# A change to a kernel

A Trainium2 kernel in raw Bass. Each change is traced through the code before it is run; then its result is given, and at the end why.

## The inputs

The reference program's inputs, by name, type and shape:

~~~text
x: float32 [32, 128, 2048]
itok_B_1_7: int32 [32]
itok_B_1_14: int32 [32]
L0_cond_weight: float32 [2048, 2048]
L0_cond_bias: float32 [2048]
L0_cond_lora_a_weights: float32 [8, 16, 2048]
L0_cond_lora_b_weights: float32 [8, 2048, 16]
L0_cond_scaling_factors: float32 [8]
L1_cond_weight: float32 [16, 2048, 2048]
~~~

## The kernel

This version passes the check below. Parts that the changes do not touch are left out, as marked.

~~~python
from contextlib import ExitStack
import concourse.bass as bass
from concourse import mybir
F32 = mybir.dt.float32
F32R = mybir.dt.float32r
I32 = mybir.dt.int32
ALU = mybir.AluOpType
P = 128
NB = 32
T = 16
HT = 8
G = 4
NG = 4
NQ = 8
NA = 8
RANK = 16
NW = 16
C1 = 4
PART = (1, 0, 3, 2)
NU = 8
K = 7
LORA_K = (2, 3, 5, 6)
LATE_K = (2, 5, 6)
NRAW = 8
# ... lines 25 to 47 stand in the diff
                if k in LATE_K:
# ... lines 49 to 56 stand in the diff
                for u in range(NU):
                    for j in range(3):
                        blocks.append(("S", g, h, kc, u, j))
                        if held:
# ... lines 61 to 67 stand in the diff
        g, k, o = index
        if g and k in (1, 4, 5, 6):
            return [("scratch", k, o)]
        return [[("w0", o, 0)],
                [("w0", o, 0), ("w0", o + HT, 0), ("w0", o + HT, 1)],
                [("w0", o, 1)],
                [("w0", o + HT, 1)],
# ... lines 75 to 97 stand in the diff
        return [("w1",) + index]
    return []
def saved(kind, index):
    return (kind == "W" and index[0] == 0 and index[1] in (1, 4, 5, 6)) or (kind == "X" and index[1] == 1)
def pool_steps(kind, index):
    if kind == "W":
        g, k, o = index
        steps = []
        if g == 0:
            steps = {1: ["sub"], 4: ["sub"], 5: ["sub"], 6: ["add"]}.get(k, [])
        if k in (0, 3) or (g == 0 and k in (4, 6)):
# ... lines 109 to 122 stand in the diff
    for b in blocks:
        ts.append(now)
# ... lines 125 to 131 stand in the diff
        if b[0] == "S" and slots[n - 1][0] != "S":
            last[NWS:] = [at[bs_done[i], b[1], LORA_K[2 + i], HT - 1] for i in range(2)]
        count = 0 if n and (b[0] == "S") != (slots[n - 1][0] == "S") else count
        slot_of[b] = count % (NS if b[0] == "S" else NWS)
        prior_of[b] = last[slot_of[b]]
        last[slot_of[b]] = at[b[:5] + (2,)] if b[0] == "S" and b[5] == 1 else at[b]
        count += 1
    def half_of(g, k):
        return (g + k) % 2
    def unit_of(g, s):
# ... lines 142 to 148 stand in the diff
    def y_done(g, h, u):
        if h == 1:
            return at["S", g, 0, C1 - 1, u, 2]
        return at["W", g, 6 if u >= 4 else 5, HT - 1]
    splits = []
    for n, b in enumerate(slots):
        free = te[prior_of[b]] if prior_of[b] is not None else -100.0
        key = max(free + 0.2, ts[at[b]] - LEAD[b[0]])
        splits.append(((-100.0, -38.5)[n] if n < 2 else key, ts[at[b]], b[0], b[1:]))
# ... lines 158 to 164 stand in the diff
                    splits += [(-42.0 + b, need, "XH", (0, b)), (-38.0 + b, need, "XH", (1, b))]
                    continue
                key = free + 0.3 + (need - free) * (b + 0.2) / 4.6
                splits.append((key, need, "X", (g, k, b)))
        for h in range(2):
            for u in range(NU):
                free, need = te[y_done(g, h, u)], ts[at["S", g, h, 0, u, 0]]
                if h == 1:
                    key = free + 3.0
                elif u < 4:
                    key = free + 4.0 + 9.0 * u
                else:
                    key = free + 1.5 + 3.0 * (u - 4)
                splits.append((key, need, "Y", (g, h, u)))
        for i, k in enumerate(LORA_K):
            for q in range(2):
# ... lines 181 to 214 stand in the diff
    dadd_no = {number["W", 0, 1, o]: o + 1 for o in range(HT)}
    def tile_done(g, k, o, part=0):
        return at["LB" if k in (2, 5) or (k == 6 and part) else "W", g, k, o]
    evictions = sorted((te[tile_done(g, k, o, part)], part, (g, k, o, part)) for g in range(NG) for k in range(1, K)
                       for o in range(HT) for part in range(2 if k in (4, 6) else 1))
    ev_no = {what: i + 1 for i, (_, _, what) in enumerate(evictions)}
    def out_no(g, h, kc, b):
        return ((g * 2 + h) * C1 + kc) * G + b
    with ExitStack() as ctx:
        def sb(name, shape, dt=F32):
            return ctx.enter_context(nc.sbuf_tensor(name, shape, dt))
        def sem(name):
            return ctx.enter_context(nc.semaphore(name))
        ops = sb("ops", [P, 2 * HT, 2, 512], F32R)
        cb = sb("cb", [P, 4, HT, 512])
        ws = sb("ws", [P, NS, 2, 1024], F32R)
        raw = sb("raw", [P, NRAW, 1024])
        lows = sb("lows", [P, G * P], F32R)
        ost = sb("ost", [P, NOST, 512])
        eye_s = sb("eye_s", [P, P])
        bias_s = sb("bias_s", [P, T])
# ... lines 236 to 244 stand in the diff
        ids_f = first[0:NB, 384:384 + IDS]
        row_f, index_row = ids_f[:, 0:NB + 1], ids_f[:, NB + 1:2 * NB + 2]
        index_col, id14_col = ids_f[:, 2 * NB + 1:2 * NB + 2], ids_f[:, NB:NB + 1]
        id7_col = ids_f[:, 2 * NB + 2:2 * NB + 3]
# ... lines 249 to 251 left out
        base, pair, key = (first[0:NB, c:c + NB + 1] for c in (704, 740, 776))
        below, put, ones = (first[0:NB, c:c + NB] for c in (812, 844, 876))
        rank, odd_i = first[0:NB, 908:909], first[0:NB, 912:912 + NB + 1].bitcast(I32)
        bank = [ctx.enter_context(nc.psum_tensor(f"acc{i}", [P, 512], F32)) for i in range(8)]
        acca = bank[7]
        s_const = sem("s_const")
        s_eye = sem("s_eye")
        s_ids = sem("s_ids")
        s_ones = sem("s_ones")
        s_key = sem("s_key")
        s_count = sem("s_count")
        s_put = sem("s_put")
        s_order = sem("s_order")
# ... lines 265 to 270 stand in the diff
        s_hi = sem("s_hi")
        s_lo = sem("s_lo")
        s_mm = sem("s_mm")
        s_ev0 = sem("s_ev0")
        s_v = sem("s_v")
        s_low = sem("s_low")
        s_ev1 = sem("s_ev1")
        s_out = [sem(f"s_out{i}") for i in range(NOST)]
# ... lines 279 to 290 stand in the diff
            if b[0] in ("W", "LB"):
# ... lines 292 to 297 stand in the diff
        for n, (key_, _, kind, index) in enumerate(splits):
            scalar_tasks.append((key_, n, "hi", index))
# ... lines 300 to 309 stand in the diff
                    for part in range(2 if k in (4, 6) else 1):
                        vector_tasks.append((te[tile_done(g, k, o, part)] + 0.5, part, "ev0", (g, k, o, part)))
            for h in range(2):
                for kc in range(C1):
# ... lines 314 to 318 left out
        scalar_tasks.sort(key=lambda t: t[:2])
        vector_tasks.sort(key=lambda t: t[:2])
        stores.sort()
        def load_order(eng, what, q, first=0, last=G):
            top = (NB, NW, NA, 2)[what]
            lo, hi = (G * q + first, G * q + last) if what < 3 else (q, q + 1)
            _, values = nc.values_load_multi_w_load_instructions(
                order_i[0:1, what, lo:hi], engines=[eng.engine], min_val=0, max_val=top - 1)
            return values
        def load_flags(eng, what, top):
            _, values = nc.values_load_multi_w_load_instructions(
                order_i[0:1, what, 0:NQ], engines=[eng.engine], min_val=0, max_val=top)
# ... lines 331 to 338 stand in the diff
            registers = {}
            def order(q, what):
                if (what, q) not in registers:
                    registers.pop((what, q - 4 if what == 0 else q - 2), None)
                    registers[what, q] = load_order(eng, what, q)
                return registers[what, q]
            eng.dma_start(ids_i, ids).then_inc(s_ids, 16)
            eng.dma_start(eye_s[:], eye).then_inc(s_eye, 16)
            def store(i, where):
                g, h, kc, b = where
                batch = order(2 * g + h, 0)[b]
                eng.wait_ge(s_ev1, i + 1)
                eng.dma_start(out[bass.ds(batch, 1), :, PART[kc] * 512:PART[kc] * 512 + 512].rearrange("a p n -> (a p) n"),
                              ost[:, i % NOST, :]).then_inc(s_out[i % NOST], 16)
            def save(n):
                kind, index = splits[n][2:4]
                r, _ = saves[n]
                if n in dadd_no:
                    eng.wait_ge(s_dadd, dadd_no[n])
                else:
                    eng.wait_ge(s_pool, pool_no[n, len(pool_steps(kind, index)) - 1])
                dst = w0_sums[sum_of[index[1]], index[2]] if kind == "W" else x_sums[index[0], index[2]]
                eng.dma_start(dst, raw[:, place[r], :]).then_inc(s_save[place[r]], 16)
            stored, waiting, ordered, batches = 0, [], False, []
            for r in range(len(place)):
                n, i, what = split_of[r]
                while waiting and raws[waiting[0]][-1][0] + SAVE_AFTER <= r:
                    save(waiting.pop(0))
                if prior[r] is not None:
                    m, j, _ = split_of[prior[r]]
                    while stored < len(stores) and stores[stored][0] <= splits[m][0]:
# ... lines 370 to 377 stand in the diff
                        else:
                            eng.wait_ge(s_pool, pool_no[m, j])
                    else:
                        eng.wait_ge(s_lo, m + 1)
                        if m in saves:
                            eng.wait_ge(s_save[place[r]], saves[m][1])
# ... lines 384 to 393 stand in the diff
                        eng.dma_start(raw[:, second, :], w0[1, 0]).then_inc(s_raw[second], 16)
                elif what[0] == "scratch":
# ... lines 396 to 419 stand in the diff
                    for b in range(2):
                        src = bt[bass.ds(order(2 * g + h, 2)[2 * q + b], 1), :, oh * 1024:(oh + 1) * 1024]
                        eng.dma_start(dst[RANK * b:RANK * (b + 1)], src.rearrange("a r n -> (a r) n"))\
                            .then_inc(done, 16)
                else:
                    _, g, h, kc, u, j = what
                    q = 2 * g + h
# ... lines 427 to 445 stand in the diff
                steps = pool_steps(kind, index)
                if kind == "X" and index == (0, 1, 0):
                    eng.wait_ge(s_lo, x_split(0, 0) + 1)
# ... lines 449 to 454 stand in the diff
                                r = raws[n][i + j][0]
                                eng.wait_ge(s_raw[place[r]], landed[r])
                        if i:
                            eng.wait_ge(s_pool, pool_no[n, i - 1])
                        a, b = raw_tile(n, i), raw_tile(n, i + 1)
                        eng.tensor_tensor(b, b, a, ALU.subtract if step == "sub" else ALU.add).then_inc(s_pool, 1)
# ... lines 461 to 463 left out
                    if i:
                        eng.wait_ge(s_pool, pool_no[n, i - 1])
                    else:
                        eng.wait_ge(s_raw[place[r]], landed[r])
# ... lines 468 to 475 stand in the diff
                            v = t[:, 512 * s2 + P * (c + s2):512 * s2 + P * (c + s2) + P]
# ... lines 477 to 490 stand in the diff
                v, hi, lo = cube(g, h, u), ops[:, k:k + 2, 0, :], ops[:, k:k + 2, 1, :]
# ... lines 492 to 512 stand in the diff
            return [(v, hi)], [(v, hi, lo)]
# ... lines 514 to 520 stand in the diff
                load_first(eng, 0, 2 + b, batches[b])
            for _, n, what, index in scalar_tasks:
                if what == "ev1":
                    g, h, kc, b = index
                    if n >= NOST:
                        eng.wait_ge(s_out[n % NOST], 16 * (n // NOST))
                    eng.wait_ge(s_mm, at["S", g, h, kc, NU - 1, max(0, b - 1)] + 1)
                    eng.copy(ost[:, n % NOST, :], l1_bank(h, kc, b)[:]).then_inc(s_ev1, 1)
                    continue
                if what == "ev0":
# ... lines 531 to 536 stand in the diff
                kind = splits[n][2]
                if n in dadd_no:
                    eng.wait_ge(s_dadd, dadd_no[n])
                elif pool_steps(kind, index):
                    eng.wait_ge(s_pool, pool_no[n, len(pool_steps(kind, index)) - 1])
                elif raws[n]:
# ... lines 543 to 550 stand in the diff
                elif kind == "X":
                    m = half_done(*index[:2])
                    if m is not None:
                        eng.wait_ge(s_mm, m + 1)
                elif kind == "Y":
                    g, h, u = index
                    eng.wait_ge(s_mm, y_done(g, h, u) + 1)
# ... lines 558 to 566 left out
                for src, hi in split_views(n)[0]:
                    ins = eng.copy(hi, src)
                ins.then_inc(s_hi, 1)
        @block.vector
        def _(eng):
# ... lines 572 to 594 left out
            eng.tensor_scalar(put, places, rank[:, 0:1], None, ALU.is_equal).then_inc(s_key, 1)
            eng.tensor_copy(wide, id7_col.to_broadcast([NB, P])).then_inc(s_key, 1)
            eng.wait_ge(s_put, 1)
            eng.tensor_copy(order_i[:, 0:2, :].rearrange("p k b -> p (k b)"), acca[0:1, 128:128 + 2 * NB])\
                .then_inc(s_order, 1)
            eng.wait_ge(s_put, 2)
            eng.tensor_copy(sorted_f[:], bank[6][:, 0:NB]).then_inc(s_order, 1)
            eng.wait_ge(s_order, 2)
            eng.tensor_copy(order_i[:, 2, :], sorted_f[0:1]).then_inc(s_order, 1)
            quads = order_i[:, 1, :].rearrange("p (q b) -> p q b", b=G)
            eng.tensor_tensor(order_i[:, 3, 0:NQ], quads[:, :, 2], quads[:, :, 3], ALU.not_equal)\
                .then_inc(s_order, 1)
# ... lines 607 to 623 stand in the diff
                    r = raws[n][2][0]
                    eng.wait_ge(s_raw[place[r]], landed[r])
                    a, b = raw_tile(n, 1), raw_tile(n, 2)
                    eng.tensor_tensor(b, b, a, ALU.add).then_inc(s_dadd, 1)
                    continue
                if what == "low":
                    g, i = n // 2, n % 2
# ... lines 631 to 651 stand in the diff
                    g, k, o, part = index
                    acc = bank_of(("W", g, k, o))[:]
                    c11, c21, c12, c22 = (cb[:, i, o, :] for i in range(4))
                    lo_bias, hi_bias = bias_s[:, o:o + 1], bias_s[:, HT + o:HT + o + 1]
                    if k in (1, 2):
                        eng.wait_ge(s_v, g * HT + o + 1)
                    if g and (k, part) in ((1, 0), (3, 0), (4, 0)):
                        h, u = {1: (1, 0), 3: (0, 4), 4: (1, 4)}[k]
                        eng.wait_ge(s_lo, number["Y", g - 1, h, u + o // 2] + 1)
# ... lines 661 to 667 left out
                    if k == 1:
                        ins = eng.tensor_tensor(c12, acc, c11, ALU.add)
                    elif k == 2:
                        ins = eng.scalar_tensor_tensor(out=c11, in0=acc, scalar=lo_bias, in1=c11,
                                                       op0=ALU.add, op1=ALU.add)
                    elif k == 3:
                        ins = eng.scalar_tensor_tensor(out=c21, in0=acc, scalar=hi_bias, in1=c12,
# ... lines 675 to 690 left out
                for src, hi, lo in split_views(n)[1]:
                    ins = eng.tensor_tensor(lo, src, hi, ALU.subtract)
                ins.then_inc(s_lo, 1)
        @block.tensor
        def _(eng):
            eng.wait_ge(s_ones, 2)
            eng.wait_ge(s_key, 2)
            for side in range(2):
                c = (NB + 1) * side
                eng.matmul(acca[0:NB, c:c + NB], ones, near[:, side, :], start=True, stop=True)
                ins = eng.matmul(acca[0:NB, c + NB:c + NB + 1], near[:, side, :], ones[:, 0:1], start=True, stop=True)
            ins.then_inc(s_count, 1)
            eng.wait_ge(s_key, 10)
            eng.matmul(acca[0:1, 128:128 + NB], index_col, put, start=True, stop=True)
            eng.matmul(acca[0:1, 128 + NB:128 + 2 * NB], id14_col, put, start=True, stop=True).then_inc(s_put, 1)
            eng.wait_ge(s_key, 11)
            eng.matmul(bank[6][:, 0:NB], wide, put, start=True, stop=True).then_inc(s_put, 1)
            eng.wait_ge(s_hi, 1)
            for i in range(WARM):
                eng.matmul(bank[0][:], ws[:, 0, 0, 0:P], ws[:, 0, 0, 0:512], start=True, stop=True)
            for blk in blocks:
                if blk == ("W", 0, 0, 2):
                    eng.wait_ge(s_order, 4)
# ... lines 714 to 733 stand in the diff
                    n, h, acc = slot_of[blk], HT * half_of(g, k), bank_of(blk)[:]
                    if o == 0 and k not in (2, 5):
                        eng.wait_ge(s_lo, x_split(g, k, 0) + 1)
                    eng.wait_ge(s_lo, number[blk] + 1)
                    if k == 6:
                        if o >= 4:
                            eng.wait_ge(s_ev0, ev_no[g, 6, o - 4, 1])
                        elif g:
                            eng.wait_ge(s_ev1, out_no(g - 1, 1, 3, o) + 1)
                    elif k == 0 and o < 3:
                        if g:
                            eng.wait_ge(s_ev1, out_no(g - 1, 1, 2, o) + 1)
# ... lines 746 to 751 left out
                    for t in range(HT):
                        wh, wl = ws[:, n, 0, P * t:P * t + P], ws[:, n, 1, P * t:P * t + P]
                        xh, xl = ops[:, h + t, 0, :], ops[:, h + t, 1, :]
                        if g == k == o == 0 and t == 4:
                            eng.wait_ge(s_lo, x_split(g, k) + 1)
                        eng.matmul(acc, wh, xh, start=(t == 0), stop=False)
                        eng.matmul(acc, wh, xl, start=False, stop=False)
                        if t == HT - 1 and k == 3:
                            i = LORA_K.index(k)
                            if o == 0:
# ... lines 762 to 768 stand in the diff
                elif blk[0] == "LB":
                    _, g, k, o = blk
                    acc, i = bank_of(blk)[:], LORA_K.index(k)
                    if o == 0:
                        eng.wait_ge(s_lo, max(number["BS", g, i, q] for q in range(2)) + 1)
                        eng.wait_ge(s_low, 4 * g + 2 * (i // 2) + 2)
                    if k == 6:
# ... lines 776 to 782 stand in the diff
                    _, g, h, kc, u, j = blk
                    c = h * C1 + kc
                    if u == 0:
                        for b in ((0, 1), (2,), (3,))[j]:
                            if c >= 2:
                                eng.wait_ge(s_ev1, out_no(g, (c - 2) // C1, (c - 2) % C1, b) + 1)
# ... lines 789 to 792 left out
                            else:
                                eng.wait_ge(s_low, 4 * g + 4)
# ... lines 795 to 798 left out
                    for s2 in range(2):
# ... lines 800 to 805 left out
                        for b in ((0, 1), (2,), (3,))[j]:
                            acc = l1_bank(h, kc, b)[:]
                            yh, yl = (ops[:, unit, w, P * b:P * b + P] for w in range(2))
                            begin, end = u == 0 and s2 == 0, u == NU - 1 and s2 == 1
                            eng.matmul(acc, yh, wh, start=begin, stop=False)
                            eng.matmul(acc, yh, wl, start=False, stop=False)
                            ins = eng.matmul(acc, yl, wh, start=False, stop=end)
                    ins.then_inc(s_mm, 1)
def kernel(x, itok_B_1_7, itok_B_1_14, L0_cond_weight, L0_cond_bias, L0_cond_lora_a_weights,
# ... lines 815 to 817 left out
    from concourse.bass_utils import run_bass_kernel_spmd as run
    c = np.ascontiguousarray
    x = np.asarray(x)
# ... lines 821 to 830 stand in the diff
        "bt": c(np.asarray(L0_cond_lora_b_weights).transpose(0, 2, 1)),
        "bias": c(np.asarray(L0_cond_bias).reshape(T, P).T),
# ... lines 833 to 840 stand in the diff
    aps = {name: nc.dram_tensor(name, a.shape, mybir.dt.from_np(a.dtype), kind="ExternalInput").ap()
           for name, a in arrays.items()}
    o = nc.dram_tensor("out", (NB, P, T * P), F32, kind="ExternalOutput").ap()
# ... lines 844 to 846 left out
~~~

## The check

Each version is built for the chip and then run in the instruction-level simulator with its race detector on. The run must end, and the outputs must be finite and agree with the reference within bounds. A version can fail by a data race, a semaphore race, a deadlock, NaN or inf, wrong values, a read of memory that it has not written, or a refusal by the build. The simulator fills memory that was never written with NaN and refuses most reads of bytes that still belong to an earlier tile.

## Change 1, to the kernel above

~~~diff
--- before.py
+++ after.py
@@ -25,23 +25,26 @@
 NWS = 4
 NS = 6
 NOST = 4
-LB0 = 3
+LA_AT = 6
 IDS = 5 * NB + 3
 STEP = 2048.0
 WARM = 9
+CONST_AT = 14
 MM = 0.2267
-LEAD = {"W": 8.0, "LA": 8.0, "S": 13.0}
+LEAD = {"W": 8.0, "S": 13.0}
 SAVE_AFTER = 5
 def plan_blocks():
     blocks = []
     held = []
     for g in range(NG):
         for k in range(K):
-            if k in (2, 5):
-                blocks.append(("LA", g, 1 if k == 2 else 3))
+            if k == 2:
+                blocks += [("LA", g, 1), ("LA", g, 3)]
             late = []
             for o in range(HT):
                 blocks.append(("W", g, k, o))
+                if (k, o) == (0, LA_AT):
+                    blocks += [("LA", g, 0), ("LA", g, 2)]
                 if held:
                     blocks += held
                     held = []
@@ -49,8 +52,6 @@
                     late.append(("LB", g, k, o))
                     if o:
                         blocks.append(late.pop(0))
-            if k in (0, 4):
-                blocks.append(("LA", g, 0 if k == 0 else 2))
             held += late
         for h in range(2):
             for kc in range(C1):
@@ -61,7 +62,7 @@
                             blocks += held
                             held = []
     return blocks
-COST = {"W": 24 * MM, "LA": 16 * MM, "LB": 0.24}
+COST = {"W": 24 * MM, "LA": 2.1, "LB": 0.24}
 LORA_COST = 0.24
 def raws_of(kind, index):
     if kind == "W":
@@ -75,23 +76,16 @@
                 [("w0", o + HT, 0), ("w0", o, 0)],
                 [("scratch", 1, o), ("w0", o, 1)],
                 [("w0", o + HT, 0), ("w0", o + HT, 1)]][k]
-    if kind == "XH":
-        return [("x", 0, 0, index[1], 0)] if index[0] == 0 else []
     if kind == "X":
         g, k, b = index
-        b11, b21, b12, b22 = (("x", g, h, b, i) for h in range(2) for i in range(2))
-        return [[b11],
-                [b12, b22, b11],
-                [b21],
-                [("t2", g, b), b21],
+        b11, _, b12, b22 = (("x", g, h, b, i) for h in range(2) for i in range(2))
+        return [[],
+                [b22],
+                [],
+                [("t2", g, b)],
                 [b12, b22],
                 [b22],
                 [b11, b12]][k]
-    if kind == "LA":
-        g, i = index
-        if i == 3:
-            return [("a0", g, 1, 0), ("a0", g, 1, 1)]
-        return [("a0", g, i // 2, i % 2)]
     if kind == "BS":
         return [("bt",) + index]
     if kind == "S":
@@ -109,14 +103,12 @@
             steps = steps + ["eye"]
         return steps
     if kind == "X":
-        return {1: ["sub", "add"], 3: ["sub"], 4: ["sub"], 6: ["sub"]}.get(index[1], [])
-    if kind == "LA":
-        return {2: ["neg"], 3: ["add"]}.get(index[1], [])
+        return {1: ["minus", "plus"], 3: ["less"], 4: ["sub"], 6: ["sub"]}.get(index[1], [])
     if kind == "S":
         g, h, kc, u, j = index
         return ["eye2"] if u // 2 == PART[kc] else []
     return []
-def program(nc, xt, a0, w0, w1, bt, bias, ids, half, scal, eye, out):
+def program(nc, xt, a0, w0, w1, bt, bias, ids, scal, eye, out):
     blocks = plan_blocks()
     at = {b: n for n, b in enumerate(blocks)}
     ts, te, now = [], [], 0.0
@@ -125,7 +117,7 @@
         now += COST[b[0]] if b[0] != "S" else (12 if b[5] == 0 else 6) * MM
         now += LORA_COST if b[0] == "W" and b[2] == 3 else 0.0
         te.append(now)
-    slots = [b for b in blocks if b[0] in ("W", "LA", "S")]
+    slots = [b for b in blocks if b[0] in ("W", "S")]
     bs_done = ["LB", "LB"]
     slot_of, prior_of, last, count = {}, {}, [None] * NS, 0
     for n, b in enumerate(slots):
@@ -142,7 +134,7 @@
         return (HT * ((g + 1) % 2) if s < HT else HT * (g % 2)) + s % HT
     def half_done(g, k):
         if k >= 2:
-            return at["LA", g, (k - 2) // 2] if k in (2, 6) else at["W", g, k - 2, HT - 1]
+            return at["W", g, k - 2, HT - 1]
         if g == 0:
             return None
         return at["S", g - 1, 1, C1 - 1, 3 if k == 0 else NU - 1, 2]
@@ -158,7 +150,7 @@
     for g in range(NG):
         for k in range(K):
             n = half_done(g, k)
-            need = ts[at["LA", g, 1 if k == 2 else 3] if k in (2, 5) else at["W", g, k, 0]]
+            need = ts[at["LA", g, 1] if k == 2 else at["W", g, k, 0]]
             free = te[n] if n is not None else -42.0 + 45.0 * k
             for b in range(G):
                 if g == k == 0:
@@ -181,34 +173,56 @@
                 need = ts[at["W", g, k, 0]]
                 splits.append((need - 16.0 + q, need, "BS", (g, i, q)))
     splits.sort()
+    splits_key = {(kind, *index): key for key, _, kind, index in splits}
     number = {(kind, *index): n for n, (_, _, kind, index) in enumerate(splits)}
     def x_split(g, k, part=1):
         if g == k == 0:
             return max(number["XH", part, b] for b in range(G))
         return max(number["X", g, k, b] for b in range(G))
-    place, prior, landed, raws = [], [], [], {}
+    place, prior, landed, raws, ring = [], [], [], {}, 0
     owner = [None] * NRAW
     fills = [0] * NRAW
     saves, save_count = {}, [0] * NRAW
     pool_no, pool_total = {}, 0
-    for n, (_, _, kind, index) in enumerate(splits):
+    extra = [(-41.0, ("first",))]
+    for g in range(NG):
+        la_key = 14.0
+        if g:
+            la_key = te[at["S", g - 1, 1, C1 - 1, NU - 1, 2]] + 8.0
+            begin = ts[at["S", g - 1, 1, 0, 0, 0]]
+            extra += [(begin + 20.0 + 8.0 * b + 32.0 * n, ("x", g, i, b, 0)) for n, i in enumerate((1, 3, 2))
+                      for b in range(G)]
+        else:
+            extra += [(splits_key["X", 0, i % 2 + 1, b] - 0.1, ("x", 0, i, b, 0)) for i in (2, 3) for b in range(G)]
+        extra.append((la_key, ("la", g, 0)))
+        extra.append((te[at["LA", g, 2]] + 0.6, ("la", g, 1)))
+        extra += [(te[at["W", g, 1, 2]] + 4.0 * b, ("x", g, 1, b, 1)) for b in range(G)]
+    extra.sort()
+    split_of = {}
+    for n, (key_, _, kind, index) in enumerate(splits):
+        while extra and extra[0][0] <= key_:
+            split_of[len(place)] = (-1, 0, extra.pop(0)[1])
+            place.append(None)
+            prior.append(None)
+            landed.append(0)
         raws[n] = []
         for what in raws_of(kind, index):
             r = len(place)
-            k = r % NRAW
+            k = ring % NRAW
+            ring += 1
             place.append(k)
             prior.append(owner[k])
-            fills[k] += 16 * {"a0": G, "bt": 2}.get(what[0], 1)
+            fills[k] += 16 * (2 if what[0] == "bt" else 1)
             landed.append(fills[k])
             raws[n].append((r, what))
             owner[k] = r
         if saved(kind, index):
-            save_count[raws[n][-1][0] % NRAW] += 16
-            saves[n] = (raws[n][-1][0], save_count[raws[n][-1][0] % NRAW])
+            k = place[raws[n][-1][0]]
+            save_count[k] += 16
+            saves[n] = (raws[n][-1][0], save_count[k])
         for step, what in enumerate(pool_steps(kind, index)):
             pool_total += 1
             pool_no[n, step] = pool_total
-    split_of = {}
     for n in raws:
         for i, (r, what) in enumerate(raws[n]):
             split_of[r] = (n, i, what)
@@ -236,9 +250,8 @@
         sorted_f = sb("sorted_f", [P, NB])
         order_i = sb("order_i", [1, 4, NB], I32)
         mask = sb("mask", [P, NB])
-        part_s = sb("part_s", [P, NB])
-        half_s = sb("half_s", [P, NB])
-        scal_s = sb("scal_s", [P, NA])
+        tiny = sb("tiny", [NB, 2])
+        scal_s = sb("scal_s", [P, 2 * NA])
         first = cb[:, 3].rearrange("p o n -> p (o n)")
         wide = first[0:NB, 0:P]
         ids_i = first[0:NB, 128:128 + IDS].bitcast(I32)
@@ -265,6 +278,8 @@
         s_mask = sem("s_mask")
         s_first = [sem(f"s_first{b}") for b in range(G)]
         s_raw = [sem(f"s_raw{i}") for i in range(NRAW)]
+        s_x = [[sem(f"s_x{i}_{b}") for b in range(G)] for i in range(1, 4)]
+        s_la = [sem(f"s_la{j}") for j in range(2)]
         s_save = [sem(f"s_save{i}") for i in range(NRAW)]
         s_pool = sem("s_pool")
         s_dadd = sem("s_dadd")
@@ -279,12 +294,19 @@
         w0_sums = nc.dram_tensor("w0_sums", (4, HT, P, 1024), F32).ap()
         x_sums = nc.dram_tensor("x_sums", (NG, G, P, 1024), F32).ap()
         sum_of = {1: 0, 4: 1, 5: 2, 6: 3}
+        def la(j, b, t):
+            c = 256 * (b % 2) + 32 * t
+            return ost[:, 2 * j + b // 2, c:c + 32]
+        def xt_tile(i, b):
+            return cb[:, i, 2 * b:2 * b + 2, :].rearrange("p t n -> p (t n)")
+        def x_ready(eng, i, b, fill):
+            eng.wait_ge(s_x[i - 1][b], 16 * fill)
         def raw_tile(n, i):
             kind, index = splits[n][2:4]
             t = raw[:, place[raws[n][i][0]], :]
             if kind == "BS":
                 return t[0:2 * RANK]
-            return t[:, 0:512] if kind == "LA" else t
+            return t
         def cube(g, h, u):
             return cb[:, 2 * h + u // 4, 2 * u % HT:2 * u % HT + 2, :]
         def bank_of(b):
@@ -292,6 +314,9 @@
                 _, g, k, o = b
                 return bank[o % 4] if k == 6 else bank[4 + (HT * k + o) % 3]
             return None
+        def acca_of(h, b):
+            c = P * ((b + h) % G)
+            return acca[32 * b:32 * b + 32, c:c + P]
         def l1_bank(h, kc, b):
             return bank[(0 if (h * C1 + kc) % 2 else 4) + b]
         scalar_tasks, vector_tasks, stores = [], [], []
@@ -300,10 +325,10 @@
             vector_tasks.append((key_ + 1.2, n, "lo", index))
             if n in dadd_no:
                 vector_tasks.append((key_ - 0.5, n, "dadd", index))
-        vector_tasks.append((50.0, 0, "mask", None))
+        vector_tasks.append((26.0, 0, "mask", None))
         for g in range(NG):
-            for i in range(2):
-                vector_tasks.append((te[at["LA", g, 2 * i + 1]] + 0.2, 2 * g + i, "low", None))
+            vector_tasks.append((te[at["LA", g, 1]] + 0.2, 2 * g, "low", None))
+            vector_tasks.append((te[at["W", g, 3, HT - 1]] + 0.2, 2 * g + 1, "low", None))
             for o in range(HT):
                 scalar_tasks.append((te[at["W", g, 0, o]] + 0.5, g * HT + o, "ev0", (g, 0, o, 0)))
                 for k in range(1, K):
@@ -331,8 +356,8 @@
             return values
         def load_first(eng, part, b, batch):
             src = xt[bass.ds(batch, 1), 0].rearrange("a p n -> (a p) n")
-            k, cols = place[raws[number["XH", 0, b]][0][0]], slice(512 * part, 512 * part + 512)
-            eng.dma_start(raw[:, k, cols], src[:, cols]).then_inc(s_first[b] if part else s_raw[k], 16)
+            cols = slice(512 * part, 512 * part + 512)
+            eng.dma_start(xt_tile(1, b)[:, cols], src[:, cols]).then_inc(s_first[b] if part else s_x[0][b], 16)
         block = ctx.enter_context(nc.Block())
         @block.sync
         def _(eng):
@@ -370,8 +395,6 @@
                         store(*stores[stored][1:])
                         stored += 1
                     kind, index = splits[m][2:4]
-                    if kind == "XH":
-                        m = number["XH", 1, index[1]]
                     if j + 1 < len(raws[m]):
                         if m in dadd_no and j == 1:
                             eng.wait_ge(s_dadd, dadd_no[m])
@@ -384,10 +407,48 @@
                 if what[0] not in ("w0", "scratch", "t2") and not ordered:
                     ordered = True
                     eng.wait_ge(s_order, 1)
+                if what[0] == "first":
+                    for b in range(2):
+                        batches.append(load_order(eng, 0, 0, b, b + 1)[0])
+                        load_first(eng, 0, b, batches[b])
+                    registers[0, 0] = batches + list(load_order(eng, 0, 0, 2, 4))
+                    eng.wait_ge(s_x[0][0], 16)
+                    for b in range(G):
+                        load_first(eng, 1, b, registers[0, 0][b])
+                    continue
+                if what[0] == "la":
+                    _, g, j = what
+                    if j:
+                        eng.wait_ge(s_mm, at["LA", g, 2] + 1)
+                    elif g:
+                        while stored < g * len(stores) // NG:
+                            store(*stores[stored][1:])
+                            stored += 1
+                        for i in range(NOST):
+                            eng.wait_ge(s_out[i], 16 * (g * NB * C1 // NOST // NG))
+                    for h in range(2):
+                        for b in range(G):
+                            src = a0[bass.ds(order(2 * g + h, 2)[b], 1), b % 2, j].rearrange("a p n -> (a p) n")
+                            cols = slice(256 * (b % 2), 256 * (b % 2) + 256)
+                            eng.dma_start(ost[:, 2 * h + b // 2, cols], src).then_inc(s_la[h], 16)
+                    continue
+                if n < 0:
+                    _, g, i, b, again = what
+                    if again:
+                        eng.wait_ge(s_pool, pool_no[number["X", g, 1, b], 1])
+                        eng.wait_ge(s_mm, at["LA", g, 0] + 1)
+                    elif g:
+                        eng.wait_ge(s_lo, number["Y", g - 1, i // 2, 4 * (i % 2) + b] + 1)
+                    elif i == 3:
+                        eng.wait_ge(s_order, 4)
+                    h, ih = (1, 1) if again else {1: (0, 0), 2: (1, 0), 3: (0, 1)}[i]
+                    src = xt[bass.ds(order(2 * g + h, 0)[b], 1), ih].rearrange("a p n -> (a p) n")
+                    eng.dma_start(xt_tile(i, b), src).then_inc(s_x[i - 1][b], 16)
+                    continue
                 dst, done = raw[:, place[r], :], s_raw[place[r]]
                 if what[0] == "w0" and n == number["W", 0, 0, 1]:
                     continue
-                elif what[0] == "w0":
+                if what[0] == "w0":
                     eng.dma_start(dst, w0[what[1], what[2]]).then_inc(done, 16)
                     if n == 0:
                         second = place[raws[number["W", 0, 0, 1]][0][0]]
@@ -396,24 +457,10 @@
                     eng.dma_start(dst, w0_sums[sum_of[what[1]], what[2]]).then_inc(done, 16)
                 elif what[0] == "t2":
                     eng.dma_start(dst, x_sums[what[1], what[2]]).then_inc(done, 16)
-                elif what[0] == "x" and splits[n][2] == "XH":
-                    if what[3] == 1:
-                        for b in range(2):
-                            batches.append(load_order(eng, 0, 0, b, b + 1)[0])
-                            load_first(eng, 0, b, batches[b])
-                        registers[0, 0] = batches + list(load_order(eng, 0, 0, 2, 4))
-                        eng.wait_ge(s_raw[place[raws[number["XH", 0, 0]][0][0]]], 16)
-                        for b in range(G):
-                            load_first(eng, 1, b, registers[0, 0][b])
                 elif what[0] == "x":
                     _, g, h, b, ih = what
                     src = xt[bass.ds(order(2 * g + h, 0)[b], 1), ih].rearrange("a p n -> (a p) n")
                     eng.dma_start(dst, src).then_inc(done, 16)
-                elif what[0] == "a0":
-                    _, g, h, ih = what
-                    for b in range(G):
-                        src = a0[bass.ds(order(2 * g + h, 2)[b], 1), ih].rearrange("a p n -> (a p) n")
-                        eng.dma_start(dst[:, P * b:P * b + P], src).then_inc(done, 16)
                 elif what[0] == "bt":
                     _, g, k, q = what
                     h, oh = k // 2, k % 2
@@ -427,19 +474,18 @@
                     src = w1[bass.ds(order(q, 1)[j + (j > 0)], 1), PART[kc], u].rearrange("a p n -> (a p) n")
                     cond = {"cond": order(q, 3)[0], "cond_hint": False} if j == 2 else {}
                     eng.dma_start(dst, src, **cond).then_inc(done, 16)
-                if r == 14:
-                    eng.dma_start(half_s[:], half).then_inc(s_const, 16)
+                if n in saves and i + 1 == len(raws[n]):
+                    waiting.append(n)
+                if r == CONST_AT:
                     eng.dma_start(scal_s[:], scal).then_inc(s_const, 16)
                     eng.dma_start(bias_s[:], bias).then_inc(s_const, 16)
-                if n in saves and i + 1 == len(raws[n]):
-                    waiting.append(n)
             for i in range(stored, len(stores)):
                 store(*stores[i][1:])
             for k in range(NOST):
                 eng.wait_ge(s_out[k], 16 * (NB * C1 // NOST))
         @block.gpsimd
         def _(eng):
-            eng.memset(mask[0:NB, 0:1], 0.0).then_inc(s_ones, 1)
+            eng.memset(tiny[:, 0:1], 0.0).then_inc(s_ones, 1)
             eng.memset(ones, 1.0).then_inc(s_ones, 1)
             eng.wait_ge(s_eye, 16)
             for n, (_, _, kind, index) in enumerate(splits):
@@ -449,6 +495,23 @@
                 elif kind == "X" and index[1] == 1 and index[2] == 0:
                     eng.wait_ge(s_mm, at["S", index[0] - 1, 1, C1 - 1, NU - 1, 2] + 1)
                 for i, step in enumerate(steps):
+                    if step in ("minus", "plus", "less"):
+                        g, _, b = index
+                        t, c = raw_tile(n, 0), {"plus": 1, "minus": 2, "less": 3}[step]
+                        if i:
+                            eng.wait_ge(s_pool, pool_no[n, i - 1])
+                        else:
+                            r = raws[n][0][0]
+                            eng.wait_ge(s_raw[place[r]], landed[r])
+                        if step == "plus" and not g:
+                            eng.wait_ge(s_first[b], 16)
+                        x_ready(eng, c, b, 2 * g + 1 if c == 1 else g + 1)
+                        x = xt_tile(c, b)
+                        if step == "less":
+                            eng.tensor_tensor(t, x, t, ALU.subtract).then_inc(s_pool, 1)
+                        else:
+                            eng.tensor_tensor(t, t, x, ALU.add if c == 1 else ALU.subtract).then_inc(s_pool, 1)
+                        continue
                     if step in ("sub", "add"):
                         for j in range(2):
                             if not (i and j == 0):
@@ -468,8 +531,6 @@
                     if step == "eye":
                         v = t[:, P * index[2]:P * index[2] + P]
                         eng.tensor_tensor(v, v, eye_s[:], ALU.add).then_inc(s_pool, 1)
-                    elif step == "neg":
-                        eng.tensor_scalar(t, t, -1.0, None, ALU.mult).then_inc(s_pool, 1)
                     else:
                         c = 2 * index[3] % 4
                         for s2 in range(2):
@@ -477,14 +538,12 @@
                             ins = eng.tensor_tensor(v, v, eye_s[:], ALU.add)
                         ins.then_inc(s_pool, 1)
         bs = ws[:, NWS:NS]
-        def a_view(n):
-            return ws[:, n, 0, :].rearrange("p (t n) -> p t n", t=HT)
         def split_views(n):
             kind, index = splits[n][2:4]
             if kind == "BS":
                 g, i, q = index
                 src, dst = raw_tile(n, 0), bs[:, i % 2, q, :]
-                return [(src, dst[r:r + 32]) for r in (32, 96, 0)], [(src, dst[0:32], dst[64:96])]
+                return [(src, dst[r:r + 32]) for r in (32, 0)], [(src, dst[0:32], dst[64:96])]
             if kind == "Y":
                 g, h, u = index
                 k = unit_of(g, 2 * u)
@@ -492,21 +551,17 @@
                 return [(v, hi)], [(v, hi, lo)]
             if kind == "XH":
                 part, b = index
-                t = raw_tile(number["XH", 0, b], 0)[:, 512 * part:512 * part + 512]
+                t = xt_tile(1, b)[:, 512 * part:512 * part + 512]
                 i = 4 * part
                 v = t.rearrange("p (t n) -> p t n", t=4)
                 hi, lo = (ops[:, i:i + 4, w, P * b:P * b + P] for w in range(2))
                 return [(v, hi)], [(v, hi, lo)]
-            t = raw_tile(n, len(raws[n]) - 1)
+            t = raw_tile(n, len(raws[n]) - 1) if raws[n] else xt_tile(index[1] + 1, index[2])
             if kind == "X":
                 g, k, b = index
                 i = HT * half_of(g, k)
                 v = t.rearrange("p (t n) -> p t n", t=HT)
                 hi, lo = (ops[:, i:i + HT, w, P * b:P * b + P] for w in range(2))
-            elif kind == "LA":
-                v = t.rearrange("p (b t r) -> p t b r", t=HT, r=RANK)
-                dst = a_view(slot_of[(kind,) + index]).rearrange("p t (b r) -> p t b r", r=RANK)
-                hi, lo = dst[:, :, 0:G], dst[:, :, G:2 * G]
             else:
                 k = slot_of[(kind,) + index]
                 v, hi, lo = t, ws[:, k, 0, :], ws[:, k, 1, :]
@@ -514,7 +569,7 @@
         @block.scalar
         def _(eng):
             eng.wait_ge(s_ones, 1)
-            eng.copy(part_s[0:NB, 0:1], mask[0:NB, 0:1])
+            eng.copy(tiny[:, 1:2], tiny[:, 0:1])
             eng.wait_ge(s_order, 1)
             batches = load_order(eng, 0, 0, 2, 4)
             for b in range(2):
@@ -531,6 +586,8 @@
                     g, k, o, _ = index
                     if g:
                         eng.wait_ge(s_lo, number["Y", g - 1, 0, o // 2] + 1)
+                    elif o == HT - 1:
+                        eng.wait_ge(s_mask, 3)
                     eng.wait_ge(s_mm, at["W", g, k, o] + 1)
                     eng.copy(cb[:, 0, o, :], bank_of(("W", g, k, o))[:]).then_inc(s_v, 1)
                     continue
@@ -543,8 +600,11 @@
                     r = raws[n][-1][0]
                     eng.wait_ge(s_raw[place[r]], landed[r])
                 elif kind == "XH":
-                    eng.wait_ge(s_first[index[1]], 16)
-                if kind in ("W", "LA", "S"):
+                    eng.wait_ge(s_first[index[1]] if index[0] else s_x[0][index[1]], 16)
+                elif kind == "X":
+                    g, k, b = index
+                    x_ready(eng, k + 1, b, 2 * g + 1 if k == 0 else g + 1)
+                if kind in ("W", "S"):
                     m = prior_of[(kind,) + index]
                     if m is not None:
                         eng.wait_ge(s_mm, m + 1)
@@ -607,17 +667,17 @@
             idsb_f = sorted_f[:]
             for _, n, what, index in vector_tasks:
                 if what == "mask":
-                    eng.wait_ge(s_const, 48)
-                    eng.tensor_scalar(mask[:], idsb_f, 0.0, scal_s[:, 0:1], ALU.is_equal, ALU.mult)\
+                    eng.wait_ge(s_const, 32)
+                    pick = cb[:, 0, HT - 1, 0:NB * NA].rearrange("p (b a) -> p b a", a=NA)
+                    eng.tensor_tensor(pick, idsb_f.unsqueeze(2).to_broadcast([P, NB, NA]),
+                                      scal_s[:, NA:2 * NA].unsqueeze(1).to_broadcast([P, NB, NA]), ALU.is_equal)\
                         .then_inc(s_mask, 1)
-                    for a in range(1, NA):
-                        eng.tensor_scalar(part_s[:], idsb_f, float(a), scal_s[:, a:a + 1], ALU.is_equal,
-                                          ALU.mult).then_inc(s_mask, 1)
-                        eng.wait_ge(s_mask, 2 * a)
-                        eng.tensor_tensor(mask[:], mask[:], part_s[:], ALU.add).then_inc(s_mask, 1)
-                        eng.wait_ge(s_mask, 2 * a + 1)
-                    eng.tensor_tensor(mask[:], mask[:], half_s[:], ALU.mult).then_inc(s_mask, 1)
-                    eng.wait_ge(s_mask, 2 * NA)
+                    eng.wait_ge(s_mask, 1)
+                    eng.tensor_tensor(pick, pick, scal_s[:, 0:NA].unsqueeze(1).to_broadcast([P, NB, NA]), ALU.mult)\
+                        .then_inc(s_mask, 1)
+                    eng.wait_ge(s_mask, 2)
+                    eng.tensor_reduce(mask[:], pick, mybir.AxisListType.X, ALU.add).then_inc(s_mask, 1)
+                    eng.wait_ge(s_mask, 3)
                     continue
                 if what == "dadd":
                     eng.wait_ge(s_pool, pool_no[n, 0])
@@ -631,21 +691,18 @@
                     eng.wait_ge(s_mm, at["LA", g, 2 * i + 1] + 1)
                     if n:
                         eng.wait_ge(s_mm, at["W", g, 3, HT - 1] + 1 if i else at["LB", g - 1, 6, HT - 1] + 1)
-                    for q in range(2):
-                        b, to_ = G * n + 2 * q, 2 * P * q
-                        for src_row, to in ((32 * q, 0), (32 * q, 64), (64 + 32 * q, 96)):
-                            m = mask[src_row:src_row + 32, b:b + 2].unsqueeze(2).to_broadcast([32, 2, P])
-                            acc = acca[src_row:src_row + 32, to_:to_ + 2 * P].rearrange("p (b t) -> p b t", b=2)
-                            dst = lows[to:to + 32, to_:to_ + 2 * P].rearrange("p (b t) -> p b t", b=2)
-                            ins = eng.tensor_tensor(dst, acc, m, ALU.mult)
+                    for b in range(G):
+                        rows, cols = slice(32 * b, 32 * b + 32), slice(P * b, P * b + P)
+                        for to in (0, 64):
+                            ins = eng.tensor_scalar(lows[to:to + 32, cols], acca_of(i, b),
+                                                    mask[rows, G * n + b:G * n + b + 1], None, ALU.mult)
                     ins.then_inc(s_low, 1)
                     eng.wait_ge(s_low, 2 * n + 1)
                     for b in range(G):
-                        src_row, cols = 32 * (b // 2), slice(P * b, P * b + P)
+                        rows, cols = slice(32 * b, 32 * b + 32), slice(P * b, P * b + P)
                         ins = eng.scalar_tensor_tensor(
-                            out=lows[32:64, cols], in0=acca[src_row:src_row + 32, cols],
-                            scalar=mask[src_row:src_row + 32, G * n + b:G * n + b + 1], in1=lows[0:32, cols],
-                            op0=ALU.mult, op1=ALU.subtract)
+                            out=lows[32:64, cols], in0=acca_of(i, b), scalar=mask[rows, G * n + b:G * n + b + 1],
+                            in1=lows[0:32, cols], op0=ALU.mult, op1=ALU.subtract)
                     ins.then_inc(s_low, 1)
                     continue
                 if what == "ev0":
@@ -714,20 +771,20 @@
                     differ = load_flags(eng, 3, 1)
                 if blk[0] == "LA":
                     _, g, i = blk
-                    k = (0, 2, 4, 5)[i]
-                    n, h = slot_of[blk], HT * half_of(g, k)
-                    eng.wait_ge(s_lo, number[blk] + 1)
-                    if i % 2:
-                        eng.wait_ge(s_lo, x_split(g, k) + 1)
-                    elif i == 0 and g:
+                    h, ih = i // 2, i % 2
+                    for b in range(G):
+                        if g == i == 0:
+                            eng.wait_ge(s_first[b], 16)
+                        c, fill = ((1, 2 * g + 1), (3, g + 1), (2, g + 1), (1, 2 * g + 2))[i]
+                        x_ready(eng, c, b, fill)
+                    eng.wait_ge(s_la[h], 16 * G * (2 * g + ih + 1))
+                    if i == 0 and g:
                         eng.wait_ge(s_ev1, out_no(g - 1, 1, 2, 3) + 1)
-                    elif i == 2:
-                        eng.wait_ge(s_low, 4 * g + 2)
                     for t in range(HT):
-                        for w in range(2):
-                            ins = eng.matmul(acca[:], a_view(n)[:, t, :], ops[:, h + t, w, :],
-                                             start=(i % 2 == 0 and t == 0 and w == 0),
-                                             stop=(i % 2 == 1 and t == HT - 1 and w == 1))
+                        for b in range(G):
+                            ins = eng.matmul(acca_of(h, b), la(h, b, t), xt_tile(c, b)[:, P * t:P * t + P],
+                                             start=(ih == 0 and t == 0), stop=(ih == 1 and t == HT - 1),
+                                             tile_position=(0, 32 * b))
                     ins.then_inc(s_mm, 1)
                 elif blk[0] == "W":
                     _, g, k, o = blk
@@ -762,7 +819,7 @@
                                 eng.wait_ge(s_lo, max(number["BS", g, i, q] for q in range(2)) + 1)
                             for q in range(2):
                                 cols = slice(2 * P * q, 2 * P * q + 2 * P)
-                                eng.matmul(acc[:, cols], bs[:, i % 2, q, P * o:P * o + P], lows[:, cols],
+                                eng.matmul(acc[:, cols], bs[0:96, i % 2, q, P * o:P * o + P], lows[0:96, cols],
                                            start=False, stop=False)
                         ins = eng.matmul(acc, wl, xh, start=False, stop=(t == HT - 1))
                     ins.then_inc(s_mm, 1)
@@ -776,7 +833,7 @@
                         eng.wait_ge(s_ev0, ev_no[g, 6, o, 0])
                     for q in range(2):
                         cols = slice(2 * P * q, 2 * P * q + 2 * P)
-                        ins = eng.matmul(acc[:, cols], bs[:, i % 2, q, P * o:P * o + P], lows[:, cols],
+                        ins = eng.matmul(acc[:, cols], bs[0:96, i % 2, q, P * o:P * o + P], lows[0:96, cols],
                                          start=False, stop=True, skip_group_check=True)
                     ins.then_inc(s_mm, 1)
                 else:
@@ -821,10 +878,13 @@
     at = np.arange(NB)
     quad, lane, id14 = at // G, at % G, np.asarray(itok_B_1_14)
     places = np.where(lane < 2, 2 * quad + lane, NB // 2 + 2 * quad + lane - 2)
+    a_t = np.asarray(L0_cond_lora_a_weights).reshape(NA, RANK, 2, HT, P).transpose(0, 2, 4, 3, 1)
+    a0 = np.zeros((NA, 2, 2, P, HT, 2 * RANK), np.float32)
+    a0[:, 0, :, :, :, :RANK] = a_t
+    a0[:, 1, :, :, :, RANK:] = a_t
     arrays = {
         "xt": c(x.reshape(NB, P, 2, HT, P).transpose(0, 2, 4, 3, 1)).reshape(NB, 2, P, HT * P),
-        "a0": c(np.asarray(L0_cond_lora_a_weights).reshape(NA, RANK, 2, HT, P).transpose(0, 2, 4, 3, 1))
-        .reshape(NA, 2, P, HT * RANK),
+        "a0": a0.reshape(NA, 2, 2, P, HT * 2 * RANK),
         "w0": c(np.asarray(L0_cond_weight).reshape(T, P, 2, HT, P).transpose(0, 2, 4, 3, 1)).reshape(T, 2, P, HT * P),
         "w1": c(np.asarray(L1_cond_weight).reshape(NW, C1, 512, NU, 2, P).transpose(0, 1, 3, 5, 4, 2))
         .reshape(NW, C1, NU, P, 1024),
@@ -833,8 +893,8 @@
         "ids": c(np.hstack([np.tile(id14, (NB, 1)), id14[:, None], np.tile(at, (NB, 1)), at[:, None],
                             np.asarray(itok_B_1_7)[:, None], at[:, None] < at, STEP * (at[:, None] > at),
                             np.tile(places, (NB, 1))]).astype(np.int32)),
-        "half": c((np.arange(P)[:, None] % 32 // RANK == np.arange(NB)[None, :] % 2).astype(np.float32)),
-        "scal": c(np.broadcast_to(np.asarray(L0_cond_scaling_factors).reshape(1, NA), (P, NA))),
+        "scal": c(np.broadcast_to(np.concatenate([np.asarray(L0_cond_scaling_factors), np.arange(NA)])
+                                  .astype(np.float32), (P, 2 * NA))),
         "eye": np.eye(P, dtype=np.float32),
     }
     nc = bacc.Bacc("TRN2", target_bir_lowering=False, num_devices=1, dynamic_dma_scratch_size=1024)
~~~

### Trace

1. Hunks in order.
 - Constants and `plan_blocks`: `LA` leaves the slot ring. LA(g,0) and LA(g,2) follow W(g,0,6); LA(g,1) and LA(g,3) precede W(g,2,0).
 - `raws_of`, `pool_steps`: x tiles are read from `cb` by `minus`, `plus`, `less`; the `LA` splits are gone.
 - Ring planning: `extra` DMA events (`first`, `la`, `x`) with `place` None.
 - Buffers: `tiny`, a wider `scal_s`; `part_s` and `half_s` removed; new semaphores `s_x`, `s_la`.
 - `la` tiles live in `ost`, x tiles in `cb[:, 1..3]`, and `acca_of` gives 32-row blocks of bank 7.
 - Sync, gpsimd, scalar and vector code follows these; the mask becomes three vector ops in `cb[:, 0, 7]`.
 - PE: fp32 `LA` matmuls at `tile_position=(0, 32 * b)`; LoRA matmuls shrink to 96 rows.
 - Host: `a0` is zero-padded to 32 columns, and `scal` gains the row of ids.

2. X algebra. Is the new X(k=1) the old one? The raw is b22; `minus` uses tile 2 = (h1, ih0) = b12, giving b22-b12; `plus` adds tile 1 = b11. The old steps gave the same. For k=3, `less` computes x - t with x = tile 3 = b21, as before. The value saved to `x_sums` is after both steps, since `save` waits for the last pool step. Closed.

3. Tile-1 refill. `again` waits for `pool_no[number["X", g, 1, b], 1]` and for LA(g,0). Could the scalar or vector split of X(g,0) still be reading tile 1? LA(g,0) is behind W(g,0,0) on PE, which waits on `s_lo` for `x_split`; those lo writes come after the matching hi copies. Closed. Semaphore values for tile 1 are 16*(2g+1) and 16*(2g+2), one DMA each, and the second is not issued before the first is consumed. Tiles 2 and 3 use 16*(g+1).

4. Refill for g>0. Tile (i,b) is `cb[:, i, 2b:2b+2]`. The cube with 2h+u//4=i and u%4=b covers the same bytes, and the wait is `number["Y", g - 1, i // 2, 4 * (i % 2) + b]`. For i=3, b=2 this is h=1, u=6, and `cube` gives rows 4:6 of `cb[:,3]`. Closed. Overwriting by evictions: c12 (`cb[:,2]`) is written at k=1 after W(g,1), whose first block needs every X(g,1) split, hence `minus`; LA(g,2) is earlier on PE. c21 is written at k=3, after LA(g,3). The `s_mm` wait itself stands in left-out lines.

5. `ost` as A storage. `la(j,b,t)` is slot 2j+b//2, columns 256*(b%2)+32t; the last is 256+224+32=512, inside the slot. Each fill gives `s_la[h]` 4*16=64; LA waits 64*(2g+ih+1), so 64, 128, 192, 256 and so on. Fill j=1 waits for LA(g,2), which is after LA(g,0) on PE. For g>0 the sync engine issues all earlier stores and waits for 16*8g per slot. The ev1 copies of group g come after S matmuls, which PE runs after LA(g,3). Closed.

6. Mask. `pick` is 32*8=256 of 512 columns in `cb[:,0,7]`. The scalar copy into that row waits `s_mask` 3 for o=7, g=0. `s_const` is 32 for two DMAs, matching. `scal_s[:, 8:16]` holds the ids 0..7. The steps are separated by waits 1, 2, 3. The old half mask is replaced by zero columns in `a0`: parity p fills rows 16p..16p+15 of its 32, as `bt` pairs expect. Closed.

7. LoRA operands. `lows` rows 0:32 and 64:96 hold the high part, 32:64 the remainder; `bs` rows 0:32 and 32:64 are high, 64:96 low. This gives hi*hi, lo*hi, hi*lo, and 96 rows match on both sides. The vector ops take one PSUM input each. In the remainder op the mask scalar starts at 32b and `lows` at 0; the Trainium skill says the compiler back end refuses different SBUF start partitions for such an op. The replaced line also had 32 against 0 for b=2, so this build accepted that form; the new cases are b=1 and b=3.

8. PE tiles. `lhsT` is [128,32], moving [128,128], output rows 32b..32b+31: column tile 32b agrees with the output's start partition. Different column tiles may share a bank. Shapes close.

9. Accumulation in bank 7. `start=(ih == 0 and t == 0)`, `stop=(ih == 1 and t == HT - 1)`. Take b=0, g=0:
 - LA 0 (h=0, ih=0): rows 0:32, columns 0:128, start at t=0. The partial sum stays open.
 - LA 2 (h=1, ih=0): rows 0:32, columns 128:256, start at t=0.
 - LA 1 (h=0, ih=1): rows 0:32, columns 0:128, no start.
 Does the second start touch the first group? Per the Trainium skill's PSUM page, a start clears the written bits of the whole 2 KiB bank on each 32-partition quadrant it writes, without clearing data. LA 2's start therefore clears the bits of columns 0:128 in quadrant 0.
 At LA 1, t=0 then finds the bits clear and overwrites; t=1..7 add. The ih=0 half of the contraction for h=0 is lost. The same holds for b=1,2,3, because `acca_of` keeps rows 32b for both h and shifts only columns. LA 3's written bits are sound, since no start intervenes after LA 2.

10. Is the loss visible? `low` for i=0 multiplies `acca_of(0, b)` by `mask` into `lows`, and the LoRA matmuls at k=2 and k=3 add it to `acc`. Half of the inner 2048-long sum is missing in h=0's LoRA term for every batch, so on the chip the values would stay finite but wrong unless the LoRA scale is negligible. Nothing reseeds the sum.

11. Removed wait: `elif i == 2: eng.wait_ge(s_low, 4 * g + 2)`. `low` with i=0 starts at `at["LA", g, 1] + 1` and reads bank 7 rows 32b, while LA 3, next on PE, writes the same rows in other columns of bank 7. LA 3 waits only `s_x` and `s_la`. The bytes are disjoint, but the bank and quadrant are the same and nothing orders the two; the skill calls that a collision. Whether they overlap in time depends on how late the vector queue reaches `low`.

12. Weighing. The bit clearing happens at LA 2, on every schedule, and is met first. The bank-7 overlap of `low` with LA 3 is a second fault that a bank-level detector could report before the final comparison. The remaining rearrangement closes. The forecast is finite, wrong outputs from the lost half sum, with the bank conflict as the nearest alternative.

Verdict before the run: it gives wrong values (chance of passing: 7 in 100).

### Result

The version failed with a data race.

~~~text
RaceCondition: Single-core race (core 0)
READ(order_i) without proper synchronization with prior op WRITE(order_i) which is DVE instruction #14, but this READ is only synchronized with DVE instructions through #12.
Prior Instruction I-15057 : DVE TensorCopy wait:S[s_order]>=2 out=[dt.int32@order_i_set+64:[[128, 1], [1, 32]]] in=[dt.float32@sorted_f_set:[[32, 1], [1, 32]]]  update:S[s_order]++1
Current Instruction I-185 :  SP TensorLoad out=[R[SP_tmp_load_order_i_181], R[SP_tmp_load_order_i_182], R[SP_tmp_load_order_i_183], R[SP_tmp_load_order_i_184]] in=[dt.int32@order_i_set+64:[[128, 1], [1, 4]]] 
Prior Instruction Traceback:
  File 
~~~

## Trying a fix

The message says that SP loads four entries of `order_i` from offset 64, row 2, synchronized with DVE only through #12, while DVE #14, the copy waiting for `s_order` 2, writes that row. The reader is the first `la` event: `order(2 * g + h, 2)` at key 14.0 comes before any raw slot is reused, so no `s_lo` wait precedes it, and SP has waited only for `s_order` 1. Setting `la_key = 14.0` outside the ring set this off. The first `la` must wait for `s_order` 4; placed there, the wait covers every later row-2 load. The message's traceback is cut. Steps 9 and 11 name two further faults in bank 7, mended too: the h=1 sums move to `bank[3]`, idle until k=6, after its last `s_ev1` copy.

~~~diff
--- before.py
+++ after.py
@@ -317,5 +317,5 @@
         def acca_of(h, b):
             c = P * ((b + h) % G)
-            return acca[32 * b:32 * b + 32, c:c + P]
+            return (bank[3] if h else acca)[32 * b:32 * b + 32, c:c + P]
         def l1_bank(h, kc, b):
             return bank[(0 if (h * C1 + kc) % 2 else 4) + b]
@@ -427,4 +427,6 @@
                         for i in range(NOST):
                             eng.wait_ge(s_out[i], 16 * (g * NB * C1 // NOST // NG))
+                    else:
+                        eng.wait_ge(s_order, 4)
                     for h in range(2):
                         for b in range(G):
@@ -781,4 +783,6 @@
                     if i == 0 and g:
                         eng.wait_ge(s_ev1, out_no(g - 1, 1, 2, 3) + 1)
+                    elif i == 2 and g:
+                        eng.wait_ge(s_ev1, out_no(g - 1, 1, 3, 3) + 1)
                     for t in range(HT):
                         for b in range(G):
~~~

The fourth `s_order` increment follows the row-2 write and depends on no later SP work, so the wait closes the race without a cycle. Separate banks keep both open sums. `bank[3]` is reused by W(g,6,3), behind LB(g,5,0) and its `s_low` wait; the new `s_ev1` count is already implied by the stores before the `la` refill. Remaining risks are left-out waits, reused x tiles in `cb`, and a fault that the race hid. Chance of passing: 66 in 100.

The patched version passed the check.

The run confirms that the patched version passes in the simulator; it was not run on a chip. The `s_order` wait cures the race. The try's "must wait for `s_order` 4" is too strict: a count of 3 would cover row 2, and the 4 also waits for the row-3 comparison. A wait inside `order` for row 2 would do as well. No run tested the `bank[3]` lines alone, so no run shows that they are needed; the rules on which steps 9 and 11 rest call for them.

## Why change 1 failed

The deciding rule is the Trainium skill's architecture page: engines run in parallel and synchronize only through semaphores, and unsynced access to the same memory is a hazard. In the kernel before, the first A load was a ring fill keyed near 35; by then ring reuse had made SP wait for `s_lo`, raised by later DVE instructions. A chip could take stale indices; whether timing would hide it was not run.

The trace in hindsight. Step 5 went wrong. It counted `s_la` and slots, then wrote "Closed", never asking who writes the index that `order(2 * g + h, 2)[b]` reads. Step 1's removal of A loads from the ring was not followed to the waits that left with it. The printed `prior.append(None)`, `eng.wait_ge(s_order, 1)` and the third `s_order` increment show the gap. Step 12's "The remaining rearrangement closes" is therefore false. So is its forecast of finite, wrong outputs, since the race stopped the run at the index load for the first A load.

Step 9's loss follows from the skill's bank-wide bit clearing; the run stopped earlier and did not show it. Step 11's unordered bank-7 access is likewise not run. The patched version has neither: h=1 sits in `bank[3]`, so LA 2's start and LA 3's writes leave bank 7 alone.

Step 7 miscounts: the old scalar started at 32 for both b=2 and b=3, so only b=1 is newly mismatched; b=2 and b=3 merely move to 64 and 96.

To carry over. When loads move out of a slot ring, list the waits that slot reuse had supplied before them on their engine, and check that their index registers are still loaded after the write of that row, through some semaphore wait that the write precedes.
